# A change to a kernel

A Trainium2 kernel in raw Bass. Each change is traced through the code before it is run; then its result is given, and at the end why.

## The kernel

This version passes the check below. Parts that the changes do not touch are left out, as marked.

~~~python
from contextlib import ExitStack
import numpy as np
import concourse.bass as bass
from concourse import mybir
from concourse.alu_op_type import AluOpType as ALU
F32 = mybir.dt.float32
BF16 = mybir.dt.bfloat16
I32 = mybir.dt.int32
U8 = mybir.dt.uint8
ACT = mybir.ActivationFunctionType
AX_X = mybir.AxisListType.X
LN2 = float(np.log(2.0))
P = 128
PAIR = 2 * P
QUAD = 2 * PAIR
W = 64
RING = 4
ARING = 16
EPS = 1e-5
def reached(i, n):
    return not isinstance(i, int) or i >= n
# ... lines 22 to 37 left out
def gnn_layer(nc, x, src, dst, edge_attr, dist, We1, be1, We2, be2, Wn1, bn1, Wn2, bn2,
              Ws1, bs1, Ws2, bs2, out):
    N, D = x.shape
    E = src.shape[0]
    F = 2 * D
    assert D == 64 and F == P and N > P
    PB = 125
    GN = 4 * PB
    NG = N // GN
# ... lines 47 to 53 left out
    NQ = -(-E // QUAD)
# ... lines 55 to 57 left out
    assert FULL == NQ - 1 and REMP > 0 and PAIR % REMP == 0 and REMP % 64 == 0
    NT = 4 * NQ
    RG = -(-NQ // P)
# ... lines 61 to 70 stand in the diff
        return P if g < RG - 1 else RL
    with ExitStack() as ctx:
        ctx.enter_context(nc.allow_non_contiguous_dma(reason="small tables"))
        def sb(name, shape, dt=F32):
            return ctx.enter_context(nc.sbuf_tensor(name, shape, dt))
        def sem(name):
            return ctx.enter_context(nc.semaphore(name))
        rel_tab = nc.dram_tensor("rel_tab", (RG * P, QUAD), U8, kind="Internal").ap()
        w_tab = nc.dram_tensor("w_tab", (1, RG * P * 2), I32, kind="Internal").ap()
        ident = sb("ident", [P, P])
        iota_i = sb("iota_i", [P, P], I32)
# ... lines 82 to 88 stand in the diff
        we1 = sb("we1", [P, D])
        we2 = sb("we2", [P, P])
        wn1 = sb("wn1", [P, 2, F])
        wn2 = sb("wn2", [P, D])
# ... lines 93 to 96 left out
        ws1d = sb("ws1d", [P, 2, 2, D])
        ws2d = sb("ws2d", [P, 2, D])
        epsb = sb("epsb", [P, 1])
# ... lines 100 to 106 stand in the diff
        bsum = sb("bsum", [P, 2, 4, D])
        brow1 = sb("brow1", [P, QUAD], BF16)
        brow2 = sb("brow2", [P, QUAD], BF16)
        biasb = sb("biasb", [P, QUAD], BF16)
        rows_i = sb("rows_i", [P, 2, RG, QUAD], I32)
        rows_d = sb("rows_d", [P, RG, QUAD])
        rel_u8 = sb("rel_u8", [P, RG, QUAD], U8)
# ... lines 114 to 120 left out
        relT = sb("relT", [P, NT])
# ... lines 122 to 133 left out
        relb = sb("relb", [P, RING, PAIR], U8)
        ohT = sb("ohT", [P, 2, PAIR])
        oh = sb("oh", [P, RING, 4, W])
# ... lines 137 to 143 stand in the diff
        dstT = rows_i[:, 1].rearrange("p g e -> p (g e)")[:, 0:NT].bitcast(F32)
        dst_i = rows_d[:, :, :].rearrange("p g e -> p (g e)")[:, 0:NT].bitcast(I32)
        gen_flat = sb("gen_flat", [P, 10 * P])
        gen_oh = gen_flat[:, 0:8 * P].rearrange("p (k t w) -> p k t w", k=2, w=P)
# ... lines 148 to 162 stand in the diff
        zeroed, rows_filled, consts, iotas, iota_f, dve_chain = (sem(n) for n in (
            "zeroed", "rows_filled", "consts", "iotas", "iota_f", "dve_chain"))
        src_rows, rel_rows, row_t, row_e = (sem(n) for n in ("src_rows", "rel_rows", "row_t", "row_e"))
        rel_ready, rel_stored, rel_begun, w_ready, w_stored, w_loaded = (sem(n) for n in (
            "rel_ready", "rel_stored", "rel_begun", "w_ready", "w_stored", "w_loaded"))
        span_ready, span_t, flag_ready = sem("span_ready"), sem("span_t"), sem("flag_ready")
        acc_zeroed, shifted, bias_mm, bias_ready = (sem(n) for n in ("acc_zeroed", "shifted", "bias_mm", "bias_ready"))
        w_t, w_e, b_mm, b_e = (sem(n) for n in ("w_t", "w_e", "b_mm", "b_e"))
        s_ea = [sem(f"s_ea{k}") for k in range(RING)]
        s_ga = [sem(f"s_ga{k}") for k in range(ARING)]
        s_xw = [sem(f"s_xw{k}") for k in range(RING)]
        s_rel = [sem(f"s_rel{k}") for k in range(RING)]
        xe_t, xe_e, oht_b, oh_b, z_mm, n_abs, e_abs, n_exp, e_exp, z_ln, hid_b, hg_mm, gc_b, msg_b, sc_mm, flushed = (
            sem(n) for n in ("xe_t", "xe_e", "oht_b", "oh_b", "z_mm", "n_abs", "e_abs", "n_exp", "e_exp", "z_ln", "hid_b",
                             "hg_mm", "gc_b", "msg_b", "sc_mm", "flushed"))
        g_wbc, g_dst, g_idx, g_begun, g_a, g_rel, g_src = (sem(n) for n in (
# ... lines 179 to 186 stand in the diff
            return v.rearrange("(a f) -> a f", a=1)
        def col(v):
# ... lines 189 to 195 left out
        def _(sp):
# ... lines 197 to 222 left out
            def load_rel(q, u):
# ... lines 224 to 226 left out
                for k in range(2):
                    pair = rel_tab[bass.ds(q, 1), k * PAIR:(k + 1) * PAIR]
                    sp.dma_start(relb[k * W:(k + 1) * W, u, :], pair.broadcast_to([W, PAIR])).then_inc(s_rel[u], 16)
            def load_xw(q, u, firsts):
                if reached(q, RING):
                    sp.wait_ge(w_t, q - (RING - 1))
                for k in range(2):
                    sp.dma_start(xw[k * W:(k + 1) * W, u, :], x[bass.ds(firsts[k], W), :]).then_inc(s_xw[u], 16)
# ... lines 235 to 240 left out
            def load_x():
                xv = x.rearrange("(g p b) d -> p g (b d)", p=PB, b=4)
                xg = xs[:, :, :].rearrange("p (g b) d -> p g (b d)", b=4)
                for n in range(NS):
                    some = slice(GS * n, GS * (n + 1))
                    sp.dma_start(xg[0:PB, some, :], xv[:, some, :]).then_inc(ld_x, 16)
            sp.wait_ge(w_loaded, 16)
            sp.wait_ge(rel_stored, 16)
            def fast_step(q, u):
                if isinstance(q, int):
                    firsts = [sp.value_load(w_all[0:1, q * 2 + k:q * 2 + k + 1], min_val=0, max_val=N - W)
                              for k in range(2)]
                else:
                    _, firsts = nc.values_load_multi_w_load_instructions(
                        w_all[0:1, bass.ds(q * 2, 2)], engines=(mybir.EngineType.SP,), min_val=0, max_val=N - W)
                load_rel(q, u)
                load_xw(q, u, firsts)
                if reached(q, RING):
                    load_ea(q, u)
            def general_step(q, u):
# ... lines 261 to 263 left out
                sp.dma_start(gen_idx[:, 0:4], srcT[:, bass.ds(q * 4, 4)]).then_inc(g_idx, 16)
                sp.dma_start(gen_idx[:, 4:8], dst_i[:, bass.ds(q * 4, 4)]).then_inc(g_idx, 16)
                if reached(q, RING):
                    load_ea(q, u)
            def store(g):
                sp.wait_ge(y_out, g + 1)
                rows = out[bass.ds(g * GN, GN), :].rearrange("(p b) d -> p (b d)", b=4)
                sp.dma_start(rows, xs[0:PB, bass.ds(g * 4, 4), :].rearrange("p b d -> p (b d)")).then_inc(s_out, 16)
            general = general_of(sp)
            with sp.If(general):
                sp.wait_ge(g_src, 1)
                sp.dma_start(w_bc, w_tab[:, 0:NQ * 2].broadcast_to([P, NQ * 2])).then_inc(g_wbc, 16)
                load_x()
                steps(sp, 0, NQ, RING, RING, general_step, tail=1)
                with sp.Fori(0, EARLY) as g:
                    store(g)
            with sp.Else():
                for q in range(RING):
                    fast_step(q, q)
                load_x()
                ahead = NODE0 + STEPS
# ... lines 285 to 291 stand in the diff
                    if q == TAIL0 + STEPS - 1:
                        store(EARLY - 1)
            for g in range(EARLY, NG):
                store(g)
            sp.wait_ge(s_out, 16 * NG)
        @block.gpsimd
        def _(pool):
# ... lines 299 to 302 left out
            pool.iota(iota_i[:, :], pattern=[[1, P]], base=0, channel_multiplier=0).then_inc(iotas, 1)
            pool.iota(iota_pi[:, :], pattern=[[1, 1]], base=0, channel_multiplier=1).then_inc(iotas, 1)
            def gather_rows(to, idx, done):
                for t in range(4):
                    pool.indirect_dma_start(to[:, t % 2, t // 2, :], None, x,
                                            bass.IndirectOffsetOnAxis(ap=idx[:, t:t + 1], axis=0)).then_inc(done, 16)
            def fast_step(q):
                if q % P == 0:
                    pool.wait_ge(row_e, 1 if q == 0 else 2 * RG + q // P + 1)
                if q >= ARING:
                    pool.wait_ge(xe_t, q - (ARING - 1))
                gather_rows(ga[:, q % ARING], srcT[:, 4 * q:4 * q + 4], s_ga[q % ARING])
# ... lines 315 to 333 left out
        def _(pe):
            pe.wait_ge(consts, 2)
            def transpose_rows(k, g, n):
                rows = rows_of(g)
                if n >= 2:
                    pe.wait_ge(row_e, n - 1)
                for t in range(4):
                    first = (t // 2) * PAIR + t % 2
                    mm = pe.transpose(ps[:, 6 + n % 2, t * P:t * P + rows],
                                      rows_f[k][0:rows, g, first:first + PAIR - 1:2], ident[0:rows, 0:rows])
                mm.then_inc(row_t, 1)
# ... lines 345 to 347 left out
            pe.transpose(ps[0:1, 5, 0:P], spanmax[:, 0:1], ident[:, :]).then_inc(span_t, 1)
# ... lines 349 to 362 left out
            pe.matmul(ps[:, 7, 2 * D:3 * D], shift[0:D, 2, :], ws2[0:D, :], start=True, stop=True).then_inc(bias_mm, 1)
# ... lines 364 to 366 left out
            def window_landed(q, u):
                pe.wait_ge(s_xw[u], per_ring(q, u, RING, 32))
                if reached(q, 1):
                    pe.wait_ge(w_e, q)
                if isinstance(q, int) and 1 <= q < 3:
# ... lines 372 to 379 stand in the diff
                u = v % RING
                pe.wait_ge(s_ea[u], per_ring(q, u, RING, 16) + (16 if isinstance(q, int) and q == NQ - 1 else 0))
                pe.wait_ge(s_ga[v], per_ring(q, v, ARING, 64))
                if reached(q, 1):
                    pe.wait_ge(xe_e, q)
                for k in range(2):
                    pe.transpose(ps_xe[:, k * P:(k + 1) * P], ea[:, u, k, :], ident[:, :])
                for j in range(2):
                    mm = pe.transpose(ps_xe[:, PAIR + j * P:PAIR + (j + 1) * P],
                                      ga[:, v, j, :, :].rearrange("p k d -> p (k d)"), ident[:, :])
                mm.then_inc(xe_t, 1)
            def window_share(q, u):
# ... lines 392 to 397 stand in the diff
                    half = slice(j * D, (j + 1) * D)
                    for k in range(2):
# ... lines 400 to 406 stand in the diff
                pe.wait_ge(oht_b, q + 1)
                pe.wait_ge(b_e, q + 1)
                for end in range(2):
                    for k in range(2):
                        half = slice(k * D, (k + 1) * D)
# ... lines 412 to 427 stand in the diff
                                   start=False, stop=(j == 1), skip_group_check=True)
                mm.then_inc(hg_mm, 1)
            def back(q, u):
                pe.wait_ge(oh_b, q + 1)
                pe.wait_ge(msg_b, q + 1)
                if reached(q, 1):
                    pe.wait_ge(flushed, q)
                for j in range(2):
                    for k in range(2):
                        mm = pe.matmul(ps_s[k * D:(k + 1) * D, 0:W], msg[:, u % 2, 2 * k + j, :],
# ... lines 438 to 459 stand in the diff
            def fast_step(s, v, node=None):
                known = isinstance(s, int)
                u = v % RING
                if known and s == 0:
                    for q in range(3):
                        window_landed(q, q)
                        window_turned(q)
                        if q < 2:
# ... lines 468 to 476 stand in the diff
                    transposes(s + 1, (v + 1) % ARING)
                if not known or s + 3 < NQ:
# ... lines 479 to 488 stand in the diff
                if reached(q, 1):
                    pe.wait_ge(xe_e, q)
                for k in range(2):
                    pe.transpose(ps_xe[:, k * P:(k + 1) * P], ea[:, u, k, :], ident[:, :])
                for end in range(2):
                    for j in range(2):
                        mm = pe.transpose(ps[:, 4 + end, PAIR + j * P:PAIR + (j + 1) * P],
                                          ga[:, end, j, :, :].rearrange("p k d -> p (k d)"), ident[:, :])
                mm.then_inc(xe_t, 1)
                pe.wait_ge(xe_e, q + 1)
                if reached(q, 2):
                    pe.wait_ge(hid_b, q - 1)
                for end in range(2):
                    for k in range(2):
                        half = slice(k * D, (k + 1) * D)
# ... lines 504 to 510 stand in the diff
                        pe.wait_ge(g_oh[k], q * (SB // 2) + b + 1)
                        pe.wait_ge(g_add[1 - k], q * (SB // 2) + b + 1)
                        for t in range(4):
                            mm = pe.matmul(ps_s[0:D, 0:P], msg[:, u % 2, t, :], gen_oh[:, k, t, :],
                                           start=(t == 0), stop=(t == 3))
                        mm.then_inc(g_mm[k], 1)
            general = general_of(pe)
            with pe.If(general):
                steps(pe, 0, NQ, RING, RING, general_step, tail=1)
                pe.wait_ge(flushed, NQ)
                with pe.Fori(0, NG) as g:
                    node_hidden(g)
                    node_out(g)
            with pe.Else():
                steps(pe, 0, NODE0, ARING, ARING, fast_step)
# ... lines 526 to 533 stand in the diff
        @block.scalar
        def _(act):
            act.preload_act_table_set("sigmoid_and_others")
            def evacuate_rows(to, g, n):
                act.wait_ge(row_t, n + 1)
                rows = rows_of(g)
                tv = to[:, 4 * P * g:4 * (P * g + rows)].rearrange("p (r t) -> p t r", t=4)
# ... lines 541 to 543 left out
            act.copy(tv, pv).then_inc(row_e, 1)
# ... lines 545 to 552 left out
            act.dma_start(wn2[:, :], Wn2).then_inc(ld_w, 16)
            act.dma_start(we2s[:, :], We2).then_inc(ld_w, 16)
            act.dma_start(bn1c[:, :], col(bn1)).then_inc(ld_w, 16)
            for h in range(2):
                half = slice(h * D, (h + 1) * D)
                act.dma_start(be1c[half, :], col(be1)).then_inc(ld_w, 16)
                act.dma_start(bs1c[half, :], col(bs1)).then_inc(ld_w, 16)
# ... lines 560 to 563 left out
            for h, v in enumerate((bn2, be2)):
                act.dma_start(brow[:, h, :], row(v).broadcast_to([P, D])).then_inc(ld_b, 16)
# ... lines 566 to 572 stand in the diff
            act.wait_ge(w_ready, 1)
            act.dma_start(w_tab.rearrange("a (g p c) -> p (a g) c", p=P, c=2), w_i[:, :, :]).then_inc(w_stored, 16)
            act.wait_ge(rel_ready, 1)
            act.dma_start(rel_tab.rearrange("(g p) e -> p g e", p=P), rel_u8[:, :, :]).then_inc(rel_stored, 16)
            for g in range(RG):
                tv, pv = evacuate_rows(relT, g, 1 + g)
                act.copy(tv, pv).then_inc(row_e, 1)
            act.wait_ge(w_stored, 16)
            act.dma_start(w_all[:, :], w_tab[:, 0:NQ * 2]).then_inc(w_loaded, 16)
            for r in range(RG):
                tv, pv = evacuate_rows(cutT, r, RG + 1 + r)
                act.activation(tv, pv, ACT.Sigmoid, bias=cutb[:, 0:1], scale=-5.0).then_inc(row_e, 1)
            act.preload_act_table_set("natural_log_exp_and_others")
            for r in range(1, RG):
                tv, pv = evacuate_rows(srcT, r, 2 * RG + r)
                act.copy(tv, pv).then_inc(row_e, 1)
            act.wait_ge(ld_w, 16 * 10)
            def evacuate(q, u):
# ... lines 591 to 593 left out
                act.copy(xe[:, u % 2, :, :].rearrange("p h e -> p (h e)"), ps_xe[:, :]).then_inc(xe_e, 1)
            def sizes(q, u):
# ... lines 596 to 599 left out
                act.activation(lg[:, u % 2, 0:QUAD].rearrange("p (k e) -> p k e", k=2), z[:, :, 0:PAIR],
                               ACT.Abs, bias=bn1c[:, 0:1]).then_inc(n_abs, 1)
                act.activation(lg[:, u % 2, QUAD:QUAD + PAIR].rearrange("p (j e) -> p j e", j=2), z[:, :, PAIR:PAIR + P],
                               ACT.Abs, bias=be1c[:, 0:1]).then_inc(e_abs, 1)
            def logs(q, u):
# ... lines 605 to 609 left out
                act.wait_ge(n_exp, q + 1)
# ... lines 611 to 632 stand in the diff
                act.activation(lgn[:, :], lgn[:, :], ACT.Ln, bias=1.0).then_inc(h_ln, 1)
            def node_square(g):
                act.wait_ge(y_add, g + 1)
                act.activation(sq[0:PB, :, :], xs[0:PB, bass.ds(g * 4, 4), :], ACT.Square).then_inc(y_sq, 1)
            def node_root(g):
                act.wait_ge(y_sum, g + 1)
                act.activation(lvar[0:PB, :], svar[0:PB, :], ACT.Ln, bias=epsb[0:PB, 0:1], scale=1.0 / D).then_inc(v_ln, 1)
# ... lines 640 to 646 stand in the diff
                if off == 6:
                    node_root(g)
            general = general_of(act)
# ... lines 650 to 655 stand in the diff
            with act.Else():
# ... lines 657 to 668 stand in the diff
                node_root(NG - 1)
        @block.vector
        def _(dve):
            chain = [0]
            def link(ins):
                chain[0] += 1
                ins.then_inc(dve_chain, 1)
                dve.wait_ge(dve_chain, chain[0])
# ... lines 677 to 683 left out
            dve.memset(biasb[:, :], 0.0)
            dve.memset(ones_b[:, :], 1.0)
            dve.memset(shift[:, :, :], -LN2).then_inc(zeroed, 1)
            dve.wait_ge(ld_src[0], 16)
            dve.tensor_copy(rows_f[0][:, 0, :], rows_i[:, 0, 0, :]).then_inc(src_rows, 1)
# ... lines 689 to 695 stand in the diff
            link(dve.tensor_scalar(lim[:, :], lim[:, :], GN * (NG - 1) + W - 1.0, None, ALU.min))
            dve.wait_ge(ld_dst, 16 * N_DST)
            link(dve.tensor_copy(rows_f[1][:, :, :], rows_i[:, 1, :, :]))
            drows = rows_f[1][:, :, :].rearrange("p g (k e) -> p g k e", k=2)
            dve.tensor_reduce(dmax[:, :, 0, :], drows, AX_X, ALU.max)
            link(dve.tensor_reduce(dmin[:, :, :], drows, AX_X, ALU.min))
            link(dve.tensor_scalar(dmin[:, :, :], dmin[:, :, :], float(N - W), None, ALU.min))
# ... lines 703 to 711 left out
            for k in range(2):
                ins = dve.tensor_copy(rel_u8[:, :, k * PAIR:(k + 1) * PAIR].rearrange("p g (j e) -> p g j e", j=2),
                                      rows_f[1][:, :, k * PAIR:(k + 1) * PAIR].rearrange("p g (e j) -> p g j e", j=2))
            ins.then_inc(rel_ready, 1)
            dve.wait_ge(span_t, 1)
            link(dve.tensor_reduce(flagf[0:1, 0:1], ps[0:1, 5, 0:P], AX_X, ALU.max))
            dve.tensor_scalar(flag_i[0:1, 0:1], flagf[0:1, 0:1], W - 0.5, None, ALU.is_gt).then_inc(flag_ready, 1)
            dve.wait_ge(ld_src[1], 16 * 4)
            dve.tensor_copy(rows_f[0][:, 1:RG - 1, :], rows_i[:, 0, 1:RG - 1, :])
# ... lines 721 to 727 stand in the diff
            dve.wait_ge(bias_mm, 1)
            dve.wait_ge(ld_b, 16 * 4)
# ... lines 730 to 735 stand in the diff
            link(dve.tensor_tensor(bflat, bflat, brow1[:, :], ALU.subtract))
            link(dve.tensor_copy(brow2[:, :], bflat))
            link(dve.tensor_tensor(bflat, bflat, brow2[:, :], ALU.subtract))
            dve.tensor_copy(biasb[0:1, :], brow1[0:1, :])
            dve.tensor_copy(biasb[32:33, :], brow2[32:33, :])
            dve.tensor_copy(biasb[64:65, :], bflat[64:65, :]).then_inc(bias_ready, 1)
            link(dve.tensor_reduce(bmean[:, :], bs2r[:, :], AX_X, ALU.add))
            link(dve.tensor_scalar(bmean[:, :], bmean[:, :], 1.0 / D, None, ALU.mult))
            dve.tensor_scalar(bs2r[:, :], bs2r[:, :], bmean[:, 0:1], None, ALU.subtract)
            link(dve.tensor_reduce(ws2m[:, :], ws2[:, :], AX_X, ALU.add))
            link(dve.tensor_scalar(ws2m[:, :], ws2m[:, :], 1.0 / D, None, ALU.mult))
            for h in range(2):
# ... lines 748 to 754 stand in the diff
                    link(dve.memset(cutT[p0:p1, NT - 2:NT], 0.0))
            def quad_cols(q):
                return bass.ds(q * 4, 4)
            def pick(q, u):
                dve.wait_ge(s_rel[u], per_ring(q, u, RING, 32))
                if reached(q, 2):
                    dve.wait_ge(z_mm, q - 1)
                dve.tensor_scalar(ohT[:, u % 2, :], relb[:, u, :], iota_p[:, 0:1], None,
# ... lines 763 to 770 stand in the diff
            def window_share(q, u):
# ... lines 772 to 786 stand in the diff
                    dve.wait_ge(hg_mm, q - 1)
                dve.scalar_tensor_tensor(
                    out=hid[:, u % 2, 0:QUAD].rearrange("p (k e) -> p k e", k=2),
                    in0=ps[:, 2 * (u % 2):2 * (u % 2) + 2, 0:PAIR], scalar=neg_b[:, 0:1],
                    in1=lg[:, u % 2, 0:QUAD].rearrange("p (k e) -> p k e", k=2), op0=ALU.max, op1=ALU.add)
                dve.scalar_tensor_tensor(
# ... lines 793 to 810 stand in the diff
                    firsts[:] = [dve.value_load(w_all[0:1, q * 2 + k:q * 2 + k + 1], min_val=0, max_val=N - W)
                                 for k in range(2)]
                else:
                    _, firsts[:] = nc.values_load_multi_w_load_instructions(
                        w_all[0:1, bass.ds(q * 2, 2)], engines=(mybir.EngineType.DVE,), min_val=0, max_val=N - W)
                dve.wait_ge(sc_mm, q + 1)
                if reached(q, 1):
                    dve.wait_ge(flushed, q)
                for k in range(2):
                    half = slice(k * D, (k + 1) * D)
                    ins = dve.tensor_tensor(acc[half, bass.ds(firsts[k], W)], acc[half, bass.ds(firsts[k], W)],
                                            ps_s[half, 0:W], ALU.add)
                ins.then_inc(flushed, 1)
            def fast_step(s, u, node=None):
                known = isinstance(s, int)
                if known and s == 0:
                    window_turned(0, 0)
                    window_share(0, 0)
                    window_turned(1, 1)
                    window_share(1, 1)
# ... lines 831 to 853 stand in the diff
                dve.wait_ge(x_sum, k + 1)
                dve.scalar_tensor_tensor(out=xs[0:PB, bass.ds(k * 4, 4), :], in0=xs[0:PB, bass.ds(k * 4, 4), :],
                                         scalar=2.0, in1=bs2r[0:PB, :].unsqueeze(1).broadcast_to([PB, 4, D]),
                                         op0=ALU.mult, op1=ALU.add).then_inc(x_two, 1)
                dve.wait_ge(x_two, k + 1)
                dve.scalar_tensor_tensor(
                    out=xs[0:PB, bass.ds(k * 4, 4), :],
                    in0=xmean[0:PB, bass.ds(k * 4, 4)].unsqueeze(2).broadcast_to([PB, 4, D]),
# ... lines 862 to 868 stand in the diff
                    for k in range(2):
                        done = q * SB + b * 2 + k + 1 + q
                        dve.wait_ge(g_rel, done)
                        dve.tensor_tensor(gen_oh[:, k, :, :], iota_n[:, :].unsqueeze(1).broadcast_to([P, 4, P]),
                                          gen_rel[:, k, :].unsqueeze(2).broadcast_to([P, 4, P]),
                                          ALU.is_equal).then_inc(g_oh[k], 1)
# ... lines 875 to 878 left out
                        cols = bass.ds((b * 2 + k) * P, P)
                        dve.tensor_tensor(acc[0:D, cols], acc[0:D, cols], ps_s[0:D, 0:P],
# ... lines 881 to 894 stand in the diff
                dve.wait_ge(y_sum, g + 1)
                dve.tensor_scalar(veps[0:PB, :], svar[0:PB, :], 1.0 / D, EPS, ALU.mult, ALU.add).then_inc(v_eps, 1)
            def node_scale(g):
                y, a, c = rstd[0:PB, :], rsq[0:PB, :], rcor[0:PB, :]
                dve.wait_ge(r_exp, g + 1)
                dve.scalar_tensor_tensor(out=a, in0=y, scalar=-0.5, in1=y, op0=ALU.mult, op1=ALU.mult).then_inc(r_sq, 1)
                dve.wait_ge(r_sq, g + 1)
                dve.wait_ge(v_eps, g + 1)
                dve.tensor_tensor(c, a, veps[0:PB, :], ALU.mult).then_inc(r_cor, 1)
                dve.wait_ge(r_cor, g + 1)
                dve.scalar_tensor_tensor(out=a, in0=c, scalar=1.5, in1=y, op0=ALU.add, op1=ALU.mult).then_inc(r_ready, 1)
                dve.wait_ge(r_ready, g + 1)
                rows = xs[0:PB, bass.ds(g * 4, 4), :]
                dve.tensor_tensor(rows, rows, a.unsqueeze(2).broadcast_to([PB, 4, D]), ALU.mult).then_inc(y_out, 1)
# ... lines 909 to 916 stand in the diff
                    node_scale(g)
# ... lines 918 to 920 left out
            with dve.If(general):
                dve.memset(flagf[0:1, 1:2], 0.0).then_inc(g_src, 1)
                dve.wait_ge(g_wbc, 16)
                for k in range(2):
                    dve.tensor_tensor(dstT.rearrange("p (q k j) -> p q k j", k=2, j=2)[:, :, k],
                                      relT[:, :].rearrange("p (q k j) -> p q k j", k=2, j=2)[:, :, k],
                                      w_bc.rearrange("p (q c) -> p q c", c=2)[:, :, k:k + 1].broadcast_to([P, NQ, 2]),
                                      ALU.add).then_inc(g_dst, 1)
# ... lines 929 to 940 left out
            with dve.Else():
                for s in range(RING):
                    fast_step(s, s)
                dve.wait_ge(ld_x, 16 * NS)
                with dve.Fori(1, NG + 1) as k:
                    for u in range(RING):
                        fast_step(k * RING + u, u)
                    center(k - 1)
# ... lines 949 to 957 stand in the diff
                node_add(NG - 1)
                node_sum(NG - 1)
                node_scale(NG - 1)
# ... lines 961 to 978 left out
~~~

## The check

Each version is built for the chip and then run in the instruction-level simulator with its race detector on. The run must end, and the outputs must be finite and agree with the reference within bounds. A version can fail by a data race, a semaphore race, a deadlock, NaN or inf, wrong values, a read of memory that it has not written, or a refusal by the build. The simulator fills memory that was never written with NaN and refuses most reads of bytes that still belong to an earlier tile.

## Change 1, to the kernel above

~~~diff
--- before.py
+++ after.py
@@ -61,10 +61,11 @@
     RL = NQ - (RG - 1) * P
     assert RG > 1 and RL > 1
     STEPS = 8
-    NODE0 = 204
+    NODE0 = 206
+    BACK = 4
     EARLY = NG - 3
     TAIL0 = NODE0 + STEPS * EARLY
-    assert NODE0 % RING == 0 and EARLY % 2 == 0 and TAIL0 + STEPS < NQ < TAIL0 + 2 * STEPS
+    assert NODE0 % 2 == 0 and EARLY % 2 == 0 and TAIL0 + STEPS < NQ < TAIL0 + STEPS + 3
     def group_at(s):
         return EARLY + (s - TAIL0) // STEPS, (s - TAIL0) % STEPS
     def rows_of(g):
@@ -82,7 +83,6 @@
         iota_pi = sb("iota_pi", [P, 1], I32)
         iota_n = sb("iota_n", [P, P])
         iota_p = sb("iota_p", [P, 1])
-        iota_w = sb("iota_w", [P, W], U8)
         ones_b = sb("ones_b", [P, P], BF16)
         shift = sb("shift", [P, 3, P])
         cutb = sb("cutb", [P, 1])
@@ -100,7 +100,7 @@
         be1c = sb("be1c", [P, 1])
         bn1c = sb("bn1c", [P, 1])
         bs1c = sb("bs1c", [P, 1])
-        neg_b = sb("neg_b", [P, 3])
+        neg_b = sb("neg_b", [P, 2])
         bs2r = sb("bs2r", [P, D])
         bmean = sb("bmean", [P, 1])
         brow = sb("brow", [P, 2, D])
@@ -137,7 +137,7 @@
         xe = sb("xe", [P, 2, 2, PAIR])
         lg = sb("lg", [P, 2, QUAD + PAIR])
         hid = sb("hid", [P, 2, QUAD + PAIR])
-        gcut = sb("gcut", [P, PAIR])
+        gcut = sb("gcut", [P, 2, PAIR])
         msg = sb("msg", [P, 2, 4, D])
         rows_f = [rows_i[:, 0].bitcast(F32), rows_i[:, 1].bitcast(F32), rows_d]
         w_bc = rows_i[:, 0].rearrange("p g e -> p (g e)")[:, 0:NQ * 2]
@@ -148,15 +148,18 @@
         gen_idx = gen_flat[:, 8 * P:8 * P + 8].bitcast(I32)
         gen_rel = gen_flat[:, 9 * P:9 * P + 8].rearrange("p (k t) -> p k t", k=2)
         lgn = sb("lgn", [P, 2 * PB])
+        reln = sb("reln", [P, 2 * PB])
         hidn = sb("hidn", [P, 2 * PB])
         sq = sb("sq", [P, 4, D])
         svar, veps, lvar, rstd, rsq, rcor = (sb(n, [P, 4]) for n in ("svar", "veps", "lvar", "rstd", "rsq", "rcor"))
         ps = ctx.enter_context(nc.psum_tensor("ps", [P, 8, 512], F32))
-        ps_xe, ps_n, ps_hg, ps_s = (ps[:, b, :] for b in (4, 5, 6, 7))
+        ps_xe, ps_s = ps[:, 4, :], ps[:, 7, :]
+        ps_hg = [ps[:, 6, :], ps[:, 5, :]]
         ps_b = ps_s[:, P:2 * P]
         ps_w = ps_s[0:D, 2 * P:3 * P]
-        ps_h = ps_n[:, 0:2 * PB]
-        ps_y = ps_n[0:PB, PAIR:2 * PAIR]
+        ps_iota = ps_s[:, 3 * P:3 * P + W]
+        ps_h = ps[:, 0:2, 3 * P:3 * P + PB]
+        ps_y = ps[0:PB, 2:4, 3 * P:4 * P]
         ld_src = [sem(f"ld_src{k}") for k in range(2)]
         ld_dst, ld_dist, ld_x, ld_wn, ld_w, ld_bd, ld_b = (sem(n) for n in (
             "ld_dst", "ld_dist", "ld_x", "ld_wn", "ld_w", "ld_bd", "ld_b"))
@@ -179,8 +182,8 @@
             "g_wbc", "g_dst", "g_idx", "g_begun", "g_a", "g_rel", "g_src"))
         g_oh, g_mm, g_add = ([sem(f"{n}{k}") for k in range(2)] for n in ("g_oh", "g_mm", "g_add"))
         x_sum, x_two, xc_ready = sem("x_sum"), sem("x_two"), sem("xc_ready")
-        h_mm, h_abs, h_exp, h_ln, h_b, y_mm, y_add, y_sq, y_sum, y_out, s_out = (sem(n) for n in (
-            "h_mm", "h_abs", "h_exp", "h_ln", "h_b", "y_mm", "y_add", "y_sq", "y_sum", "y_out", "s_out"))
+        h_mm, h_abs, h_relu, h_exp, h_ln, h_b, y_mm, y_add, y_sq, y_sum, y_out, s_out = (sem(n) for n in (
+            "h_mm", "h_abs", "h_relu", "h_exp", "h_ln", "h_b", "y_mm", "y_add", "y_sq", "y_sum", "y_out", "s_out"))
         v_eps, v_ln, r_exp, r_sq, r_cor, r_ready = (sem(n) for n in ("v_eps", "v_ln", "r_exp", "r_sq", "r_cor", "r_ready"))
         block = ctx.enter_context(nc.Block())
         def row(v):
@@ -285,7 +288,7 @@
                 steps(sp, RING, ahead, 0, RING, fast_step)
                 with sp.Fori(0, EARLY - 1) as g:
                     for u in range(STEPS):
-                        fast_step(g * STEPS + (ahead + u), u % RING)
+                        fast_step(g * STEPS + (ahead + u), (ahead + u) % RING)
                     store(g)
                 for q in range(TAIL0, NQ):
                     fast_step(q, q % RING)
@@ -372,8 +375,10 @@
                     pe.wait_ge(b_e, q)
                 elif reached(q, 2):
                     pe.wait_ge(b_e, q - 1)
-                if reached(q, 6):
-                    pe.wait_ge(flushed, q - 5)
+                if reached(q, 7):
+                    pe.wait_ge(flushed, q - 6)
+                elif q >= 5:
+                    pe.wait_ge(oh_b, q - 4)
             def window_turned(u):
                 pe.transpose(ps_w, xw[:, u, :], ident[:, :]).then_inc(w_t, 1)
             def transposes(q, v):
@@ -392,6 +397,8 @@
                 pe.wait_ge(w_e, q + 1)
                 if reached(q, 1):
                     pe.wait_ge(b_e, q)
+                if isinstance(q, int) and q == NQ - 1:
+                    pe.wait_ge(flushed, q - 5)
                 pe.matmul(ps_b, xwT[:, u % 2, :], wn1[0:D, 1, :], start=True, stop=True).then_inc(b_mm, 1)
             def gates_in(u, slot):
                 for j in range(2):
@@ -400,7 +407,7 @@
                         mm = pe.matmul(ps[k * D:(k + 1) * D, 2 * (u % 2) + j, PAIR:PAIR + P], we1[half, :],
                                        xe[half, slot, 0, k * P:(k + 1) * P], start=True, stop=True)
                 return mm
-            def front(q, u):
+            def front(q, u, node=None):
                 pe.wait_ge(xe_e, q + 1)
                 if reached(q, 2):
                     pe.wait_ge(hid_b, q - 1)
@@ -412,16 +419,18 @@
                         weights, rows = (wn1[half, 0, :], xe[half, u % 2, 1, :]) if end == 0 else (bw[half, u, :], ohT[half, u % 2, :])
                         pe.matmul(ps[:, 2 * (u % 2) + k, 0:PAIR], weights, rows,
                                   start=(end == 0), stop=(end == 1), skip_group_check=True)
+                if node is not None:
+                    node_step(q, *node)
                 gates_in(u, u % 2).then_inc(z_mm, 1)
-            def mid(q, u):
+            def mid(q, u, hg, ring):
                 pe.wait_ge(hid_b, q + 1)
-                if reached(q, 1):
-                    pe.wait_ge(msg_b, q)
-                pe.matmul(ps_hg[:, :], ones_b[:, :], biasb[:, :], start=True, stop=False, skip_group_check=True)
+                if reached(q, ring):
+                    pe.wait_ge(msg_b, q - (ring - 1))
+                pe.matmul(hg, ones_b[:, :], biasb[:, :], start=True, stop=False, skip_group_check=True)
                 for t in range(4):
-                    pe.matmul(ps_hg[:, t * D:(t + 1) * D], hid[:, u % 2, t * P:(t + 1) * P], wn2[:, :],
+                    pe.matmul(hg[:, t * D:(t + 1) * D], hid[:, u % 2, t * P:(t + 1) * P], wn2[:, :],
                               start=False, stop=False, skip_group_check=True)
-                gates = ps_hg[:, PAIR:2 * PAIR].rearrange("p (k j d) -> p k j d", k=2, j=2)
+                gates = hg[:, PAIR:2 * PAIR].rearrange("p (k j d) -> p k j d", k=2, j=2)
                 for j in range(2):
                     mm = pe.matmul(gates[:, :, j, :], hid[:, u % 2, QUAD + j * P:QUAD + (j + 1) * P],
                                    we2[:, :].rearrange("p (k d) -> p k d", k=2),
@@ -438,22 +447,23 @@
                                        oh[:, u, 2 * k + j, :], start=(j == 0), stop=(j == 1))
                 mm.then_inc(sc_mm, 1)
             def node_hidden(g):
-                if reached(g, 1):
-                    pe.wait_ge(y_add, g)
                 sums = acc[:, bass.ds(g * GN, GN)].rearrange("f (p b) -> f b p", b=4)
                 for h in range(2):
-                    mm = pe.matmul(ps_h.rearrange("f (c p) -> f c p", c=2), ws1d[:, h, :, :].rearrange("f i d -> f (i d)"),
-                                   sums[:, 2 * h:2 * h + 2, :], start=(h == 0), stop=(h == 1))
+                    for c in range(2):
+                        mm = pe.matmul(ps_h[:, c, :], ws1d[:, h, :, :].rearrange("f i d -> f (i d)"), sums[:, 2 * h + c, :],
+                                       start=(h == 0), stop=(h == 1), skip_group_check=True)
                 mm.then_inc(h_mm, 1)
             def node_out(g):
                 pe.wait_ge(h_b, g + 1)
+                if reached(g, 1):
+                    pe.wait_ge(y_add, g)
                 for c in range(2):
-                    mm = pe.matmul(ps_y[:, c * P:(c + 1) * P], hidn[:, c * PB:(c + 1) * PB],
+                    mm = pe.matmul(ps_y[:, c, :], hidn[:, c * PB:(c + 1) * PB],
                                    ws2d[:, :, :].rearrange("f h d -> f (h d)"), start=True, stop=True)
                 mm.then_inc(y_mm, 1)
             def node_step(s, g, off):
                 if off == 0:
-                    pe.wait_ge(flushed, s - 2)
+                    pe.wait_ge(flushed, s - BACK)
                     node_hidden(g)
                 if off == 3:
                     node_out(g)
@@ -468,9 +478,7 @@
                             window_share(q, q)
                     transposes(0, 0)
                 if not known or s < NQ:
-                    front(s, u)
-                if node is not None:
-                    node_step(s, *node)
+                    front(s, u, node)
                 if not known or s + 3 < NQ:
                     window_landed(s + 3, (u + 3) % RING)
                 if not known or s + 1 < NQ:
@@ -479,10 +487,10 @@
                     window_turned((u + 3) % RING)
                 if not known or s + 2 < NQ:
                     window_share(s + 2, (u + 2) % RING)
-                if not known or s >= 2:
-                    back(s - 2, (u - 2) % RING)
+                if not known or s >= 3:
+                    back(s - 3, (u - 3) % RING)
                 if not known or 1 <= s <= NQ:
-                    mid(s - 1, (u - 1) % RING)
+                    mid(s - 1, (u - 1) % RING, ps_hg[(u - 1) % 2], 2)
             def general_step(q, u):
                 pe.wait_ge(s_ea[u], per_ring(q, u, RING, 16) + (16 if isinstance(q, int) and q == NQ - 1 else 0))
                 pe.wait_ge(g_a, q * 128 + 128)
@@ -504,7 +512,7 @@
                         pe.matmul(ps[:, 2 * (u % 2) + k, 0:PAIR], wn1[half, end, :], xe[half, end, 1, :],
                                   start=(end == 0), stop=(end == 1), skip_group_check=True)
                 gates_in(u, 0).then_inc(z_mm, 1)
-                mid(q, u)
+                mid(q, u, ps_hg[0], 1)
                 with pe.Fori(0, SB // 2) as b:
                     for k in range(2):
                         pe.wait_ge(msg_b, q + 1)
@@ -526,8 +534,9 @@
                 with pe.Fori(0, EARLY - 1, 2) as g:
                     for u in range(2 * STEPS):
                         fast_step(g * STEPS + (NODE0 + u), (NODE0 + u) % ARING, (g + u // STEPS, u % STEPS))
-                for s in range(TAIL0, NQ + 2):
+                for s in range(TAIL0, NQ + 3):
                     fast_step(s, s % ARING, group_at(s))
+                node_out(NG - 2)
                 pe.wait_ge(flushed, NQ)
                 node_hidden(NG - 1)
                 node_out(NG - 1)
@@ -566,7 +575,6 @@
             act.dma_start(bs2r[:, :], row(bs2).broadcast_to([P, D])).then_inc(ld_b, 16)
             act.wait_ge(iotas, 2)
             act.copy(iota_n[:, :], iota_i[:, :]).then_inc(iota_f, 1)
-            act.copy(iota_w[:, :], iota_i[:, 0:W]).then_inc(iota_f, 1)
             for h in range(2):
                 ins = act.activation(iota_p[h * W:(h + 1) * W, :], iota_pi[h * W:(h + 1) * W, :], ACT.Copy, bias=float(-W * h))
             ins.then_inc(iota_f, 1)
@@ -611,22 +619,28 @@
                 act.activation(ln_n, ln_n, ACT.Ln, bias=1.0)
                 act.wait_ge(e_exp, q + 1)
                 act.activation(ln_e, ln_e, ACT.Ln, bias=1.0).then_inc(z_ln, 1)
-            def fast_step(q, u):
+            def fast_step(q, u, node=None):
                 if isinstance(q, int) and q == 0:
                     evacuate(0, 0)
                 sizes(q, u)
+                if node is not None and node[1] == 0:
+                    node_sizes(node[0])
                 if not isinstance(q, int) or q + 1 < NQ:
                     evacuate(q + 1, (u + 1) % RING)
                 logs(q, u)
+                if node is not None:
+                    node_step(*node)
             def general_step(q, u):
                 act.wait_ge(xe_t, q + 1)
                 act.copy(xe[:, 0, :, :].rearrange("p h e -> p (h e)"), ps_xe[:, :])
-                act.copy(xe[:, 1, 1, :], ps_n[:, PAIR:2 * PAIR]).then_inc(xe_e, 1)
+                act.copy(xe[:, 1, 1, :], ps[:, 5, PAIR:2 * PAIR]).then_inc(xe_e, 1)
                 sizes(q, u)
                 logs(q, u)
+            def node_sizes(g):
+                act.wait_ge(h_mm, g + 1)
+                act.activation(lgn[:, :].rearrange("p (c n) -> p c n", c=2), ps_h, ACT.Abs, bias=bs1c[:, 0:1]).then_inc(h_abs, 1)
+                act.activation(reln[:, :].rearrange("p (c n) -> p c n", c=2), ps_h, ACT.Relu, bias=bs1c[:, 0:1]).then_inc(h_relu, 1)
             def node_log(g):
-                act.wait_ge(h_mm, g + 1)
-                act.activation(lgn[:, :], ps_h, ACT.Abs, bias=bs1c[:, 0:1]).then_inc(h_abs, 1)
                 act.wait_ge(h_abs, g + 1)
                 act.activation(lgn[:, :], lgn[:, :], ACT.Exp, scale=-1.0).then_inc(h_exp, 1)
                 act.wait_ge(h_exp, g + 1)
@@ -640,7 +654,7 @@
                 act.wait_ge(v_ln, g + 1)
                 act.activation(rstd[0:PB, :], lvar[0:PB, :], ACT.Exp, scale=-0.5).then_inc(r_exp, 1)
             def node_step(g, off):
-                if off == 1:
+                if off == 0:
                     node_log(g)
                 if off == 5:
                     node_square(g)
@@ -650,6 +664,7 @@
             with act.If(general):
                 steps(act, 0, NQ, RING, RING, general_step, tail=1)
                 with act.Fori(0, NG) as g:
+                    node_sizes(g)
                     node_log(g)
                     node_square(g)
                     node_root(g)
@@ -657,12 +672,11 @@
                 steps(act, 0, NODE0, RING, RING, fast_step)
                 with act.Fori(0, EARLY) as g:
                     for u in range(STEPS):
-                        fast_step(g * STEPS + (NODE0 + u), u % RING)
-                        node_step(g, u)
+                        fast_step(g * STEPS + (NODE0 + u), (NODE0 + u) % RING, (g, u))
                 for q in range(TAIL0, NQ):
-                    fast_step(q, q % RING)
-                    node_step(*group_at(q))
+                    fast_step(q, q % RING, group_at(q))
                 node_square(NG - 2)
+                node_sizes(NG - 1)
                 node_log(NG - 1)
                 node_root(NG - 2)
                 node_square(NG - 1)
@@ -689,7 +703,7 @@
             dve.wait_ge(iotas, 2)
             link(dve.tensor_copy(quad_f[:, :], iota_pi[:, :]))
             for g in range(RG):
-                past = P * g - (NODE0 - 2)
+                past = P * g - (NODE0 - BACK)
                 ins = dve.tensor_scalar(lim[:, g:g + 1], quad_f[:, :], GN / STEPS,
                                         GN / STEPS * past + GN + W - 1.0, ALU.mult, ALU.add)
             link(ins)
@@ -721,7 +735,7 @@
             dve.tensor_copy(rows_f[0][0:RL, RG - 1, :], rows_i[0:RL, 0, RG - 1, :]).then_inc(src_rows, 1)
             dve.memset(acc[:, :], 0.0).then_inc(acc_zeroed, 1)
             dve.wait_ge(ld_w, 16 * 10)
-            for n, b in enumerate((bn1c, be1c, bs1c)):
+            for n, b in enumerate((bn1c, be1c)):
                 dve.tensor_scalar(neg_b[:, n:n + 1], b[:, :], -1.0, None, ALU.mult)
                 ins = dve.tensor_scalar(shift[:, n, :], shift[:, n, :], b[:, 0:1], None, ALU.add)
             ins.then_inc(shifted, 1)
@@ -730,6 +744,8 @@
             link(dve.tensor_tensor(brow[:, :, :].rearrange("p h d -> p (h d)"), ps[:, 7, 0:2 * D],
                                    brow[:, :, :].rearrange("p h d -> p (h d)"), ALU.add))
             link(dve.tensor_tensor(bs2r[:, :], ps[:, 7, 2 * D:3 * D], bs2r[:, :], ALU.add))
+            dve.wait_ge(iota_f, 2)
+            link(dve.tensor_copy(ps_iota, iota_n[:, 0:W]))
             link(dve.tensor_copy(bsum[:, :, :, :], brow[:, :, :].unsqueeze(2).broadcast_to([P, 2, 4, D])))
             bflat = bsum[:, :, :, :].rearrange("p h k d -> p (h k d)")
             link(dve.tensor_copy(brow1[:, :], bflat))
@@ -748,7 +764,7 @@
                 half = slice(h * D, (h + 1) * D)
                 dve.tensor_copy(ws1d[:, h, h, :], ws1[:, :])
                 link(dve.tensor_scalar(ws2d[half, h, :], ws2[half, :], ws2m[half, 0:1], None, ALU.subtract))
-            dve.wait_ge(iota_f, 3)
+            dve.wait_ge(iota_f, 2)
             dve.wait_ge(row_e, XCOLS)
             for p0, p1 in ((REMP // 2, 64), (64, P)):
                 if p0 < p1:
@@ -763,8 +779,8 @@
                                   ALU.is_equal).then_inc(oht_b, 1)
             def window_turned(q, u):
                 dve.wait_ge(w_t, q + 1)
-                if reached(q, 5):
-                    dve.wait_ge(sc_mm, q - 4)
+                if reached(q, 6):
+                    dve.wait_ge(sc_mm, q - 5)
                 elif q >= 2:
                     dve.wait_ge(b_mm, q if q >= 3 else q - 1)
                 dve.tensor_copy(xwT[:, u % 2, :], ps_w).then_inc(w_e, 1)
@@ -772,15 +788,14 @@
                 dve.wait_ge(b_mm, q + 1)
                 if reached(q, RING):
                     dve.wait_ge(z_mm, q - (RING - 1))
-                if reached(q, 4):
-                    dve.wait_ge(sc_mm, q - 3)
+                if reached(q, 5):
+                    dve.wait_ge(sc_mm, q - 4)
                 dve.tensor_copy(bw[:, u, :], ps_b).then_inc(b_e, 1)
             def one_hot(q, u):
-                if reached(q, RING):
-                    dve.wait_ge(sc_mm, q - (RING - 1))
-                for t in range(4):
-                    ins = dve.tensor_scalar(oh[:, u, t, :], iota_w[:, :], relT[:, bass.ds(q * 4 + t, 1)], None, ALU.is_equal)
-                ins.then_inc(oh_b, 1)
+                if reached(q, 2):
+                    dve.wait_ge(sc_mm, q - 1)
+                dve.tensor_tensor(oh[:, u, :, :], ps_iota.unsqueeze(1).broadcast_to([P, 4, W]),
+                                  relT[:, quad_cols(q)].unsqueeze(2).broadcast_to([P, 4, W]), ALU.is_equal).then_inc(oh_b, 1)
             def hidden(q, u):
                 dve.wait_ge(z_ln, q + 1)
                 if reached(q, 2):
@@ -793,18 +808,18 @@
                     out=hid[:, u % 2, QUAD:QUAD + PAIR].rearrange("p (j e) -> p j e", j=2),
                     in0=ps[:, 2 * (u % 2):2 * (u % 2) + 2, PAIR:PAIR + P], scalar=neg_b[:, 1:2],
                     in1=lg[:, u % 2, QUAD:QUAD + PAIR].rearrange("p (j e) -> p j e", j=2), op0=ALU.max, op1=ALU.add).then_inc(hid_b, 1)
-            def message(q, u, scattered=sc_mm):
+            def message(q, u, hg, scattered=sc_mm):
                 dve.wait_ge(hg_mm, q + 1)
-                dve.tensor_tensor(gcut[:, :].rearrange("p (t d) -> p t d", d=D),
-                                  ps_hg[:, PAIR:2 * PAIR].rearrange("p (t d) -> p t d", d=D),
+                dve.tensor_tensor(gcut[:, u % 2, :].rearrange("p (t d) -> p t d", d=D),
+                                  hg[:, PAIR:2 * PAIR].rearrange("p (t d) -> p t d", d=D),
                                   cutT[:, quad_cols(q)].unsqueeze(2).broadcast_to([P, 4, D]),
                                   ALU.mult).then_inc(gc_b, 1)
                 dve.wait_ge(gc_b, q + 1)
                 if scattered is not None:
                     if reached(q, 2):
                         dve.wait_ge(scattered, q - 1)
-                dve.tensor_tensor(msg[:, u % 2, :, :].rearrange("p t d -> p (t d)"), ps_hg[:, 0:PAIR],
-                                  gcut[:, :], ALU.mult).then_inc(msg_b, 1)
+                dve.tensor_tensor(msg[:, u % 2, :, :].rearrange("p t d -> p (t d)"), hg[:, 0:PAIR],
+                                  gcut[:, u % 2, :], ALU.mult).then_inc(msg_b, 1)
             firsts = [None] * 2
             def flush(q, u):
                 if isinstance(q, int):
@@ -831,23 +846,25 @@
                     window_turned(2, 2)
                     pick(0, 0)
                     pick(1, 1)
-                    one_hot(0, 0)
+                if node is not None and node[1] == 4:
+                    dve.wait_ge(z_ln, s)
+                    node_add(node[0])
                 if not known or 1 <= s <= NQ:
                     hidden(s - 1, (u - 1) % RING)
+                if not known or 2 <= s <= NQ + 1:
+                    message(s - 2, (u - 2) % RING, ps_hg[(u - 2) % 2])
+                if node is not None:
+                    node_step(*node)
                 if not known or s + 2 < NQ:
                     pick(s + 2, (u + 2) % RING)
-                if not known or s + 1 < NQ:
-                    one_hot(s + 1, (u + 1) % RING)
                 if not known or s + 3 < NQ:
                     window_turned(s + 3, (u + 3) % RING)
                 if not known or s + 2 < NQ:
                     window_share(s + 2, (u + 2) % RING)
-                if not known or s >= 2:
-                    flush(s - 2, (u - 2) % RING)
-                if node is not None:
-                    node_step(*node)
                 if not known or 1 <= s <= NQ:
-                    message(s - 1, (u - 1) % RING)
+                    one_hot(s - 1, (u - 1) % RING)
+                if not known or s >= 3:
+                    flush(s - 3, (u - 3) % RING)
             def center(k):
                 dve.tensor_reduce(xmean[0:PB, bass.ds(k * 4, 4)], xs[0:PB, bass.ds(k * 4, 4), :], AX_X,
                                   ALU.add).then_inc(x_sum, 1)
@@ -862,7 +879,7 @@
                     scalar=-2.0 / D, in1=xs[0:PB, bass.ds(k * 4, 4), :], op0=ALU.mult, op1=ALU.add).then_inc(xc_ready, 1)
             def general_step(q, u):
                 hidden(q, u)
-                message(q, u, None)
+                message(q, u, ps_hg[0], None)
                 link2 = q * (SB // 2)
                 dve.tensor_copy(gen_rel[:, 0, :], dstT[:, quad_cols(q)]).then_inc(g_rel, 1)
                 with dve.Fori(0, SB // 2) as b:
@@ -881,14 +898,14 @@
                                           ALU.add).then_inc(g_add[k], 1)
                 dve.memset(flagf[0:1, 1:2], 0.0).then_inc(flushed, 1)
             def node_hidden(g):
+                dve.wait_ge(h_relu, g + 1)
                 dve.wait_ge(h_ln, g + 1)
-                dve.scalar_tensor_tensor(out=hidn[:, :], in0=ps_h, scalar=neg_b[:, 2:3],
-                                         in1=lgn[:, :], op0=ALU.max, op1=ALU.add).then_inc(h_b, 1)
+                dve.tensor_tensor(hidn[:, :], reln[:, :], lgn[:, :], ALU.add).then_inc(h_b, 1)
             def node_add(g):
                 dve.wait_ge(y_mm, g + 1)
                 dve.wait_ge(xc_ready, g + 1)
                 rows = xs[0:PB, bass.ds(g * 4, 4), :].rearrange("p (h c) d -> p c h d", c=2)
-                dve.tensor_tensor(rows, ps_y.rearrange("p (c h d) -> p c h d", c=2, h=2), rows, ALU.add).then_inc(y_add, 1)
+                dve.tensor_tensor(rows, ps_y.rearrange("p c (h d) -> p c h d", h=2), rows, ALU.add).then_inc(y_add, 1)
             def node_sum(g):
                 dve.wait_ge(y_sq, g + 1)
                 dve.tensor_reduce(svar[0:PB, :], sq[0:PB, :, :], AX_X, ALU.add).then_inc(y_sum, 1)
@@ -909,8 +926,6 @@
             def node_step(g, off):
                 if off == 2:
                     node_hidden(g)
-                if off == 4:
-                    node_add(g)
                 if off == 6:
                     node_sum(g)
                 if off == 7:
@@ -949,9 +964,10 @@
                 steps(dve, (NG + 1) * RING, NODE0, 0, RING, fast_step)
                 with dve.Fori(0, EARLY) as g:
                     for u in range(STEPS):
-                        fast_step(g * STEPS + (NODE0 + u), u % RING, (g, u))
-                for s in range(TAIL0, NQ + 2):
+                        fast_step(g * STEPS + (NODE0 + u), (NODE0 + u) % RING, (g, u))
+                for s in range(TAIL0, NQ + 3):
                     fast_step(s, s % RING, group_at(s))
+                node_add(NG - 2)
                 node_sum(NG - 2)
                 node_hidden(NG - 1)
                 node_scale(NG - 2)
~~~

### Trace

**Step 1. The diff in order.**
- Constants: NODE0 204→206, BACK=4, parity and tail asserts changed.
- SBUF: iota_w removed, neg_b narrowed to 2 columns, gcut given 2 slots, reln added (1000 bytes).
- PSUM: ps_hg is banks 6 and 5; ps_iota is bank 7 columns 384:448; ps_h is banks 0-1 columns 384:509; ps_y is banks 2-3 columns 384:512.
- h_relu added.
- SP, ACT and DVE ring indices use the real step number.
- PE: window_landed waits flushed q-6 or oh_b q-4; the last window_share waits flushed; node work moves inside front; mid has two banks; back is one step later.
- ACT: node_sizes with Abs and Relu; node_log at offset 0.
- DVE: order changed; one_hot reads PSUM; message and flush are later; hidn is reln + lgn.

**Step 2. Do the asserts and counts close?** N and E are not printed. N=12500, E=200000 fits the printed divisions: NG=25, EARLY=22, NQ=391, RG=4, TAIL0=206+176=382, and 390 < 391 < 393. PE's loop covers groups 0..21 with `(NODE0 + u) % ARING` starting at 14; g is even, so g*8 is a multiple of 16. SP starts at 214, slot 2, matching `(ahead + u) % RING`. `steps` now gets 102 iterations on DVE. Its body is left out; PE's former 204 was no multiple of 16 either, so remainders already occurred.

**Step 3. Bank 7 in a middle step s.** PE runs turned(s+3), share(s+2), back(s-3). DVE then reads turned(s+3), share(s+2), ps_iota in one_hot(s-1), and ps_s in flush(s-3). Can they overlap? PE first waits `flushed, q - 6` = s-3, posted by flush(s-4), the last bank 7 read of DVE step s-1. DVE's turned waits `sc_mm, q - 5` = s-2, posted by back(s-3), PE's last bank 7 write of the step. share waits q-4 = s-2 and one_hot waits q-1 = s-2. The bank is handed over whole.

**Step 4. First trips of that exchange.** s=0: PE's turned(3) waits w_e 3, and DVE's turned(3) waits b_mm 3, after share(2). s=1: PE waits w_e 4 and b_e 3; DVE ends with one_hot(0). s=2, q=5: PE waits `oh_b, q - 4` = 1, so the iota read is over. s=3, q=6: oh_b 2 covers one_hot(1); back(0) then posts sc_mm 1, awaited by DVE's turned(6). s=4 has flushed 1. There is no gap.

**Step 5. Last trips.** At s=388 window_landed(391) does not run. The new wait in share(390), flushed 385, is flush(384) of DVE step 387. DVE's share(390) waits sc_mm 386, back(385). At s=389 back(386) waits flushed 386. The loops to NQ+3 give s=393: back(390) and flush(390); msg_b 391 comes at DVE step 392.

**Step 6. Who keeps ps_iota alive?** DVE writes it from iota_n after `iota_f, 2` and bias_mm, as fp32, which is legal in PSUM. Later bank 7 writes use columns 0:64 (0:128 in general), 128:256 and 256:384. A start matmul clears bits, not data, as the Trainium skill's PSUM page states. The row transposes reach column 511 of bank 7. Their order against bias_mm lies partly in omitted lines; nothing printed puts one after the iota copy. one_hot has one PSUM tensor and one SBUF tensor, which is legal. iota_f now receives exactly 2 increments, iota_n and iota_p, and both printed waits ask for 2.

**Step 7. Node hidden in banks 0-1.** Offset 0 is s=206+8g, even, so front(s) already owns banks 0-1 after hid_b s-1. Both z accumulations finish before node_step, so its start flags break nothing. The loop order h, then c starts banks 0 and 1 once each and then adds. z_mm follows. ACT reads z and then ps_h before logs(s). DVE hidden(s) waits z_ln, and front(s+2) waits hid_b s+1. The h readers are therefore finished. lgn and reln are reused only after node_out(g-1) has waited h_b.

**Step 8. Node output in banks 2-3.** Offset 3 is odd, so front(s) owns banks 2-3. Is DVE's node_add at s+1 alone there? `dve.wait_ge(z_ln, s)` puts ACT's sizes of the odd quad behind it, and front two steps later waits for the hid_b that follows node_add. Waiting h_b in front(s) needs DVE step s-1 only up to node_hidden, which needs ACT step s-3. This makes no cycle. Offsets 6 and 7 need ACT step s-1, hence PE's transposes(s) in step s-1, whose window_landed needs DVE step s-2. This closes too.

**Step 9. The tail group.** Group 23 has offset 0 at s=390, where front still runs. Offset 3 at 393 is skipped because s≥NQ; `node_out(NG - 2)` replaces it. DVE does node_hidden(23) at 392, and `node_add(NG - 2)` is explicit. ACT does sizes and log at 390. PE node_hidden(24) follows node_out(23), hence h_b 24, and flushed 391. node_out(24) waits h_b 25 and y_add 24. Every node stage runs once per group.

**Step 10. Are sums complete when read?** node_hidden(g) waits flushed 206+8g-4 = 202+8g, the same count as 204+8g-2. lim uses NODE0-BACK=202, unchanged, so the guard still matches.

**Step 11. Two-slot hg, gcut and msg.** mid(q) waits `msg_b, q - 1`, meaning message(q-2), last reader of that bank and gcut slot. message(q) waits sc_mm q-1, so back(q-2) has freed msg. mid's first matmul starts the bank. The general path uses bank 6 with ring 1 and reads its transposes from bank 5. xwT[q%2] is rewritten after b_mm q or sc_mm q-5, both later than share(q-2).

**Step 12. Values.** relu(z+b)+ln(1+exp(-|z+b|)) is the whole softplus, so shift[:, 2] must stay -LN2; the shortened loop leaves it so. Index b=2h+c in `sums` matches `(h c)` in rows and `p c (h d)` in ps_y. Relu belongs to every table set by the Trainium skill's ScalarE page.

**Step 13. Weighing.** No fault was found on the printed lines. The riskiest access is DVE reading ps_iota in the bank PE writes each step, closed by `sc_mm, q - 1` on one side and `flushed, q - 6` on the other. What remains is the omitted setup order and `steps`. The forecast is a pass.

Verdict before the run: it passes the check (chance of passing: 83 in 100).

### Result

The version passed the check. It also gave the right result on a Trainium2 chip.

## Why change 1 passed

A near version failed with a data race:

~~~text
PsumBankConflict: PSUM bank conflict (core 0): PE WRITE(ps) and the earlier DVE WRITE(ps) both use PSUM bank 7, partitions 0-31, and nothing orders them: the earlier instruction is DVE instruction #57 and engine PE is only synchronized with DVE instructions through #47.
Prior Instruction I-11800 : DVE TensorCopy wait:S[row_e]>=12 out=[dt.float32@ps_set+3968:[[4096, 128], [1, 64]]] in=[dt.float32@iota_n_set:[[128, 128], [1, 64]]]  update:S[dve_chain]++1
[cut]
~~~

From that version to this one:

~~~diff
--- before.py
+++ after.py
@@ -138,5 +138,5 @@
         lg = sb("lg", [P, 2, QUAD + PAIR])
         hid = sb("hid", [P, 2, QUAD + PAIR])
-        gcut = sb("gcut", [P, PAIR])
+        gcut = sb("gcut", [P, 2, PAIR])
         msg = sb("msg", [P, 2, 4, D])
         rows_f = [rows_i[:, 0].bitcast(F32), rows_i[:, 1].bitcast(F32), rows_d]
@@ -398,4 +398,6 @@
                 if reached(q, 1):
                     pe.wait_ge(b_e, q)
+                if isinstance(q, int) and q == NQ - 1:
+                    pe.wait_ge(flushed, q - 5)
                 pe.matmul(ps_b, xwT[:, u % 2, :], wn1[0:D, 1, :], start=True, stop=True).then_inc(b_mm, 1)
             def gates_in(u, slot):
@@ -743,4 +745,6 @@
                                    brow[:, :, :].rearrange("p h d -> p (h d)"), ALU.add))
             link(dve.tensor_tensor(bs2r[:, :], ps[:, 7, 2 * D:3 * D], bs2r[:, :], ALU.add))
+            dve.wait_ge(iota_f, 2)
+            link(dve.tensor_copy(ps_iota, iota_n[:, 0:W]))
             link(dve.tensor_copy(bsum[:, :, :, :], brow[:, :, :].unsqueeze(2).broadcast_to([P, 2, 4, D])))
             bflat = bsum[:, :, :, :].rearrange("p h k d -> p (h k d)")
@@ -763,5 +767,4 @@
             dve.wait_ge(iota_f, 2)
             dve.wait_ge(row_e, XCOLS)
-            link(dve.tensor_copy(ps_iota, iota_n[:, 0:W]))
             for p0, p1 in ((REMP // 2, 64), (64, P)):
                 if p0 < p1:
@@ -808,5 +811,5 @@
             def message(q, u, hg, scattered=sc_mm):
                 dve.wait_ge(hg_mm, q + 1)
-                dve.tensor_tensor(gcut[:, :].rearrange("p (t d) -> p t d", d=D),
+                dve.tensor_tensor(gcut[:, u % 2, :].rearrange("p (t d) -> p t d", d=D),
                                   hg[:, PAIR:2 * PAIR].rearrange("p (t d) -> p t d", d=D),
                                   cutT[:, quad_cols(q)].unsqueeze(2).broadcast_to([P, 4, D]),
@@ -817,5 +820,5 @@
                         dve.wait_ge(scattered, q - 1)
                 dve.tensor_tensor(msg[:, u % 2, :, :].rearrange("p t d -> p (t d)"), hg[:, 0:PAIR],
-                                  gcut[:, :], ALU.mult).then_inc(msg_b, 1)
+                                  gcut[:, u % 2, :], ALU.mult).then_inc(msg_b, 1)
             firsts = [None] * 2
             def flush(q, u):
~~~

The easiest place to break is the one-time write of `ps_iota` in bank 7, before the step-by-step exchange begins. The near version wrote it after `dve.wait_ge(row_e, XCOLS)`. The message names that TensorCopy as DVE #57 and says PE is synchronized only through #47.

Ten DVE instructions follow the `biasb[64:65, :]` copy up to the late iota copy: five for bmean, bs2r and ws2m, four in the `for h` loop, then the iota copy. So #47 is the instruction that carries `.then_inc(bias_ready, 1)`. A PE write to bank 7 could therefore meet the copy. The PE instruction is cut from the message; likely it is the first `window_turned`, which writes `ps_w`.

The passing version writes iota as `link(dve.tensor_copy(ps_iota, iota_n[:, 0:W]))`, before the biasb copies. `link` makes DVE wait for its completion, so bias_ready now covers it. PE's wait on bias_ready is not printed, but the message's #47 shows that the ordering reaches PE. On the other side, `dve.wait_ge(bias_mm, 1)` holds the copy behind the bias matmuls in bank 7.

The rule is in the message and on the PSUM page: two engines on one bank and quadrant need an order, even at disjoint columns. After the first trips, `flushed, q - 6` and `sc_mm, q - 5` hand the bank over; the last `window_share`, which no `window_landed` precedes in its step, relies on the added `pe.wait_ge(flushed, q - 5)`. The near version lacked that wait and the second gcut slot too, but its message concerns neither.

The trace in hindsight. The forecast was right, but the trace closed only the step-by-step exchange, with its first and last trips. Steps 3 to 5 recount correctly for the loop. Step 6 asked whether the iota values survive. It never asked which signal orders DVE's setup write before PE's next bank 7 write, and its row-transpose order rested on left-out lines. Step 13 named the per-step read as riskiest, while the near run broke at the setup write.

Step 11 is false in one value: "rewritten after b_mm q". At q = 2 the wait is b_mm 1, which still covers share(0). Step 2 left the body of `steps` open; the simulator pass and the correct chip result give no sign of a fault there or in the setup order.

To carry over. When a constant is placed in a PSUM bank that another engine also writes, check that the setup write is covered by a signal that engine waits for ahead of its next write to that bank and quadrant, even at other columns.
